# A change to a kernel

A Trainium2 kernel in raw Bass for eight cores. Each change is traced through the code before it is run; then its result is given, and at the end why.

## The inputs

The reference program's inputs, by name, type and shape, before any split over the cores:

~~~text
x: float32 [16, 56, 56, 384]
L0_conv_w_h: float32 [384, 384]
L0_conv_b_h: float32 [384]
L0_conv_w_c: float32 [384, 384]
L0_conv_b_c: float32 [384]
L0_conv_w_r1: float32 [384, 96]
L0_conv_b_r1: float32 [96]
L0_conv_w_r2: float32 [96, 1152]
L0_conv_b_r2: float32 [1152]
L0_conv_w_p: float32 [384, 384]
L0_conv_b_p: float32 [384]
~~~

## The kernel

This version passes the check below. Parts that the changes do not touch are left out, as marked.

~~~python
import numpy as np
import concourse.bass as bass
from concourse import mybir
from contextlib import ExitStack
WINDOW_W, WINDOW_C = 5, 20
LOW, HIGH = WINDOW_C // 2, WINDOW_C - WINDOW_C // 2 - 1
SHIFT_PERIOD = 8
SHIFTS = (-2, -1, 0, 1, 2, 1, 0, -1)
MOVED = tuple(r for r in range(SHIFT_PERIOD) if SHIFTS[r])
STILL = tuple(r for r in range(SHIFT_PERIOD) if not SHIFTS[r])
GROUPS = 32
EPS = 1e-5
TINY = 2.0 ** -63
P = 128
CORES = 8
ERF_TOP = (-2.72614225801306e-10, 2.77068142495902e-08, -2.10102402082508e-06, -5.69250639462346e-05,
           -7.34990630326855e-04, -2.95459980854025e-03, -1.60960333262415e-02)
ERF_LOW = (0.0, 0.0, -1.45660718464996e-05, -2.13374055278905e-04, -1.68282697438203e-03,
           -7.37332916720468e-03, -1.42647390514189e-02)
def geometry(shape):
    B, H, W, C = shape
    g = dict(B=B, H=H, W=W, C=C, KT=C // P, NPX=H * W, ROWS=8)
    g["PITCH"] = W + 2
    g["CHUNKS"] = H // g["ROWS"]
    g["CPX"] = g["ROWS"] * W
    return g
def edge_rows(C):
    KT, rows, at = C // P, [], 0
    for k in range(KT - 1):
        rows.append((k, P - LOW, LOW, at))
        at += LOW
    for k in range(1, KT):
        rows.append((k, 0, HIGH, at))
        at += HIGH
    return rows, at
def channel_slabs(C):
    KT, each = C // P, P // SHIFT_PERIOD
    def block(t, r):
        return [t * P + q * SHIFT_PERIOD + r for q in range(each)]
    last = [block(KT - 1, r) for r in MOVED]
    more = SHIFT_PERIOD - len(MOVED)
    slabs = [sum([block(t, r) for r in MOVED] + last[more * t:more * (t + 1)], []) for t in range(KT - 1)]
    rest = sum(last[more * (KT - 1):], [])
    return slabs, rest, [c for c in range(C) if c % SHIFT_PERIOD in STILL]
def constant_blob(g):
    C, KT, W, H = g["C"], g["KT"], g["W"], g["H"]
    blobs, at = ([], []), {}
    def put(name, a, blob=0):
        full = np.zeros((P, a.shape[1]), np.float32)
        full[:a.shape[0]] = a
        n = sum(b.shape[1] for b in blobs[blob])
        blobs[blob].append(full)
        at[name] = (n, n + a.shape[1])
# ... lines 54 to 70 left out
        edge = np.zeros((P, P))
# ... lines 72 to 93 left out
    def __init__(self, eng, sem, per_image, image):
        self.eng, self.sem, self.per, self.base, self.k = eng, sem, per_image, per_image * image, 0
    def __call__(self, ins):
        self.k += 1
        ins.then_inc(self.sem, 1)
    def settle(self):
        self.eng.wait_ge(self.sem, self.base + self.k)
    def then(self, ins):
        self(ins)
        self.settle()
    def end(self):
        assert self.k == self.per, (self.k, self.per)
def build(nc, g, at, xP, whT, whsT, wcT, w_p, w_r1, w_r2, vecs, blob, ones, outP):
    f32, f16, bf16 = mybir.dt.float32, mybir.dt.float16, mybir.dt.bfloat16
    ALU, ACT, AX = mybir.AluOpType, mybir.ActivationFunctionType, mybir.AxisListType
    B, H, W, C, KT, NPX = (g[k] for k in ("B", "H", "W", "C", "KT", "NPX"))
    ROWS, CHUNKS, CPX, PITCH = (g[k] for k in ("ROWS", "CHUNKS", "CPX", "PITCH"))
    assert B == 2
    CQ = w_r1.shape[1]
    BANK = 512
    HALO = 2 * W
    SLAB = ROWS * PITCH
    LEAD = WINDOW_W
    ROW = LEAD + SLAB
    WS = 64.0
    GM = KT * CHUNKS
    NF = 2 * KT
    SLOT = (0, 1, 2, 0, 1, 2, 1)
    SLOTS = 3
    USES = [SLOT.count(s) for s in range(SLOTS)]
    slabs, rest, still = channel_slabs(C)
    FULL, REST = len(slabs), len(rest)
    REST_K = 3 * REST
    NH = FULL * P + REST_K
    EACH = P // SHIFT_PERIOD
    STILL_AT, STILL_STEP = STILL[0], STILL[1] - STILL[0]
    XG0, XG1, XH, XA = 14, 14, 12, 10
    READS = ((0, 1, 2, 3, 4, 5, 6), (6, 5, 4, 0, 1, 2, 3))
    STAGED = (4, 5, 6)
    END = CHUNKS - 1
    LAST = CHUNKS * B - 1
    WIDE = END - 1
    EDGES, EDGE_N = edge_rows(C)
    LOWROW = P // 2
    EDGE_K = LOWROW + EDGE_N
# ... lines 139 to 141 left out
    with ctx:
        def sb(name, shape, dt=f32):
            return ctx.enter_context(nc.sbuf_tensor(name, shape, dt))
        def sem(name):
            return ctx.enter_context(nc.semaphore(name))
# ... lines 147 to 150 left out
        def part_of_arena(name):
            a = 0
            for other, n in parts.items():
                if other == name:
                    return arena[:, a:a + n]
                a += n
# ... lines 157 to 181 left out
        edge = sb("edge", [P, 2, 2, SLAB])
        def ratio_rows(flat):
            return flat.rearrange("p (t n) -> p t n", t=KT)
# ... lines 185 to 237 left out
        ps_md = ctx.enter_context(nc.psum_tensor("ps_md", [P, 4, BANK], f32))
        ps_nums = ctx.enter_context(nc.psum_tensor("ps_nums", [P, KT, BANK], f32))
# ... lines 240 to 243 left out
        ps_p = ctx.enter_context(nc.psum_tensor("ps_p", [P, BANK], f32))
        fold_ps = [*ps_num, *ps_den]
        spare_edge = sh[:, :, :, :].rearrange("p s k n -> p (s k n)")
        E_N = 2 * SLAB
        second = ratio_rows(spare_edge[:, 4 * E_N:4 * E_N + 2 * KT * ROW].bitcast(f32))
        def squares(done):
            return second if done >= CHUNKS and (done - CHUNKS) % 2 == 0 else xq
        def squares_last(done):
            return max((d + 1 for d in range(done) if squares(d) is squares(done)), default=0)
        buffers = [(sums[:, b, :, :, :], edge[:, b, :, :]) for b in range(2)]
        for b in range(2):
            a, e = (b + 1) * 2 * SLAB, b * 2 * E_N
            buffers.append((hl[:, :, :, a:a + 2 * SLAB].bitcast(f32).rearrange("p t q n -> p q t n"),
                            spare_edge[:, e:e + 2 * E_N].bitcast(f32).rearrange("p (q n) -> p q n", q=2)))
        def buffer(done):
            if done < CHUNKS:
                return buffers[2 if done == END else done % 2]
            return buffers[(3, 0, 1, 2)[(done - CHUNKS) % 4]]
        def window_sums(done):
            return buffer(done)[0][:, 0, :, :] if done < CHUNKS else image1_sums[done - CHUNKS]
        def last_use(done):
            return max((d for d in range(done) if buffer(d)[0] is buffer(done)[0]), default=None)
        def lent(t, start, n, parts=P):
            return x1_flat[0:parts, t * NPX + start:t * NPX + start + n]
        def by_tile(a):
            return a.rearrange("p (t n) -> p t n", t=KT)
        wh_in, wp_in = (by_tile(lent(n, 0, KT * C)) for n in range(2))
        wr1 = by_tile(lent(0, 2 * KT * C, KT * CQ))
        def k(name, parts=P):
            a, b = at[name]
            return cst[0:parts, a:b]
        def k16(name):
            a, b = at[name]
            return one16[:, a:b]
# ... lines 278 to 284 left out
        def rows_of(a, lead):
            return a[:, lead:lead + SLAB].rearrange("p (r w) -> p r w", w=PITCH)[:, :, 0:W]
        def high(a):
            return a.bitcast(bf16).rearrange("p (n h) -> p n h", h=2)[:, :, 1]
        def windows(a):
            return a.rearrange("p (r w) -> p r w", w=PITCH)[:, :, WINDOW_W // 2:WINDOW_W // 2 + W]
        def shifted(eng, slot, times):
            eng.wait_ge(s_sh[slot], 16 * len(MOVES) * times)
            eng.wait_ge(s_shr[slot], 16 * len(REST_MOVES) * times)
        def folded(c):
            return (REST_K if c == FULL else P), (KT + c if c < KT else c - KT)
        def staged(img, d):
            return img > 0 and d in STAGED
        def x_chunk(img, d, part):
            if staged(img, d):
                return stg[:, STAGED.index(d), :, part, :]
            return hl[:, :, part, HALO + d * CPX:HALO + (d + 1) * CPX]
        def x_loaded(img, c):
            return xin[:, c % 2, :, :] if img else first_x[c]
        def x1_rows(kt, c):
            return rows_of(x1[:, c, kt, :], LEAD)
        def ratio_tile(done, n):
            return rows_of(ratio(done)[:, n, :], LEAD)
        def ratio_all(done):
            return ratio(done)[:, :, LEAD:ROW].rearrange("p t (r w) -> p t r w", w=PITCH)[:, :, :, 0:W]
        def all_pixels(banks):
            return banks[:, :, 0:CPX].rearrange("p t (r w) -> p t r w", w=W)
        def pixels(bank):
            return bank.rearrange("p (r w) -> p r w", w=W)
        def ratio(done):
            return ratios[done % len(ratios)]
# ... lines 316 to 363 left out
        s_g = sem("gates_ready")
        s_gh = sem("gated_high_written")
        s_gl = sem("gated_low_written")
        s_gc = sem("w_c_gated")
        s_gz = sem("still_channels_added")
        s_b = sem("bias_product")
        s_br = sem("bias_ready")
        s_f = sem("fold_product")
        s_fd = sem("fold_diagonal")
        s_fh = sem("fold_high")
        s_fl = sem("fold_low")
        s_mm = sem("projected")
        s_yb = sem("mean_taken_off")
        s_me = sem("x1_written")
        s_st1 = sem("x1_stats_written")
        s_stc = sem("staged_copied")
        s_x1z = sem("x1_pads_cleared")
        s_rz = sem("ratio_pads_cleared")
        s_s = [sem(f"sums_written{b}") for b in range(B)]
        s_fix = sem("cut_sums_completed")
        s_q = sem("squares_written")
        s_qw = sem("square_sums_written")
        s_tap = sem("cut_windows_scaled")
        s_sq = sem("sums_squared")
        s_lo = sem("num_sums_low_written")
        s_e = [sem(f"edges_copied{b}") for b in range(2)]
        s_ep = [sem(f"edges_copied_by_pool{b}") for b in range(2)]
        s_el = sem("edges_low_written")
        s_den = sem("den_ready")
        s_num = sem("num_ready")
        s_ln = sem("log_written")
        s_rec = sem("reciprocal_written")
        s_rat = sem("ratio_written")
        s_st = [sem(f"x1_stored{c}") for c in range(CHUNKS)]
        s_acc = [sem(f"ratio_added{b}") for b in range(len(ratios))]
        s_out = sem("last_out_written")
        s_last = sem("last_out_stored")
        def den_bank(done, n):
            if done == LAST:
                return (ps_m[0], ps_p, ps_m[1])[n][:, 0:CPX]
            return (ps_dens[:, n, :] if done >= WIDE else ps_den[(KT * done + n) % 2])[:, 0:CPX]
        def logged(done, n):
            if done < WIDE:
                return KT * done + n
            return KT * WIDE + done - WIDE + (n if done == LAST else min(n, 1))
        def wait(eng, s, value):
            if value > 0:
                eng.wait_ge(s, value)
        ROUND_READ = ("read:0 read:1 read:2 read:3 read:4 read:5 read:6 moments0 lost norm0 pads hidden gate bias",)
        ROUND_FOLD = ("fold:0 late:5 fold:1 late:6 fold:2 fold:3 fold:4 fold:5",)
        ROUND_FIRST = (
            "project:0.0 keep:0.0 read:0 project:0.1 keep:0.1 project:0.2 keep:0.2 read:1",
            "project:1.0 keep:1.0 read:2 project:1.1 keep:1.1 project:1.2 keep:1.2 window:0@1",
            "project:2.0 keep:2.0 read:3 project:2.1 keep:2.1 project:2.2 keep:2.2 window:1@1",
            "project:3.0 keep:3.0 read:4 project:3.1 keep:3.1 read:5 project:3.2 keep:3.2",
            "project:4.0 keep:4.0 read:6 project:4.1 keep:4.1 moments0 lost project:4.2 keep:4.2",
            "project:5.0 keep:5.0 norm0 project:5.1 keep:5.1 project:5.2 keep:5.2 pads hidden",
            "project:6.0 keep:6.0 gate shift:2 project:6.1 keep:6.1 bias project:6.2 keep:6.2",
        )
        ROUND_BOTH = (
            "staged moments1 fold:0 fold:1 gather norm1 fold:2 fold:3 fold:4 fold:5 clear square:0 fix:0 project:0.0 keep:0.0 "
            "ssq:0 energy:0 project:0.1 keep:0.1 edges:0 low:0 square:1 fix:1 project:0.2 keep:0.2 ssq:1 energy:1 edge:0 "
            "edges:1 low:1 window:0@2 project:1.0 keep:1.0 project:1.1 keep:1.1 project:1.2 keep:1.2 window:1@2",
        ) + tuple(
            f"tile:{c}.0 tile:{c}.1 tile:{c}.2 window:{c + 2} fix:{c + 2} square:{c + 2} quotient:{c}.0 quotient:{c}.1 "
            f"quotient:{c}.2 edge:{c + 1} project:{c + 2}.0 keep:{c + 2}.0 project:{c + 2}.1 keep:{c + 2}.1 ssq:{c + 2} energy:{c + 2} "
            f"edges:{c + 2} project:{c + 2}.2 keep:{c + 2}.2 add:{c} low:{c + 2} "
            + (f"window:{c + 2}@2" if c < END - 3 else f"window:{END} fix:{END} square:{END}")
            for c in range(END - 2)) + (
            f"project:{END}.0 keep:{END}.0 energy:{END} project:{END}.1 keep:{END}.1 ssq:{END} window:{END - 1}@2 "
            f"project:{END}.2 keep:{END}.2 edge:{END - 1} edges:{END}",)
        A, Z = END - 2, END - 1
        ROUND_LAST = (
            f"moments1 tile:{A}.0@1 quotient:{A}.0@1 tile:{A}.1@1 gather norm1 fix:0 square:0 quotient:{A}.1@1 "
            f"tile:{A}.2@1 ssq:0 energy:0 edges:0 quotient:{A}.2@1 edge:{END}@1 add:{A}@1 dens:{Z}@1 nums:{Z}@1 square:1 "
            f"logs:{Z}@1 fix:1 window:{END} ratio:{Z}@1 edge:0 ssq:1 energy:1 edges:1 add:{Z}@1 dens:{END}@1 nums:{END}@1 "
            f"logs:{END}@1 ratio:{END}@1 add:{END}@1 fix:2 square:2",
        ) + tuple(f"dens:{c} " + (f"ahead:{END} " if c == END - 1 else "")
                  + f"nums:{c} logs:{c} energy:{c + 2} edge:{c + 1} ssq:{c + 2} edges:{c + 2} ratio:{c} add:{c} "
                  f"fix:{c + 3} square:{c + 3}" for c in range(CHUNKS))
        BY_CHUNK = ("add", "ahead", "low", "square", "window", "fix", "ssq", "energy", "edges", "edge", "tile", "quotient", "dens", "nums", "logs", "ratio")
        def items(words, i):
            for word in " ".join(words).split():
                word, _, img = word.partition("@")
                what, _, at_ = word.partition(":")
                c, _, n = at_.partition(".")
                c, n = int(c or 0), int(n or 0)
                if what not in BY_CHUNK or c < CHUNKS:
                    yield (what, c, n), int(img or i)
        def rounds(do):
            for words, i in ((ROUND_READ, -1), (ROUND_FOLD, 0), (ROUND_FIRST, 0), (ROUND_BOTH, 1), (ROUND_LAST, 2)):
                for it, img in items(words, i):
                    do(it, img)
        BY_POOL = (0, 1, 2, 4)
        LATE = (5, 6)
        LAST_SLAB = [name for name in at if name.startswith("slab")][-1]
        block = ctx.enter_context(nc.Block())
        def shift(eng, i, c, moves, ready):
            same = [d for d in range(CHUNKS) if SLOT[d] == SLOT[c]]
            prev = [d for d in same if d < c]
            if prev:
                eng.wait_ge(s_mm, GM * i + KT * (prev[-1] + 1))
            elif i:
                eng.wait_ge(s_mm, GM * (i - 1) + KT * (same[-1] + 1))
            for place, row, parts, tiles, src_parts in moves:
                a = HALO + c * CPX - SHIFTS[place] * W
                eng.dma_start(sh[row:row + EACH, SLOT[c], parts, 2:2 + CPX],
                              hl[place:P:SHIFT_PERIOD, tiles, src_parts, a:a + CPX]).then_inc(ready[SLOT[c]], 16)
        MOVES, REST_MOVES = [], []
        for j, place in enumerate(MOVED):
            MOVES.append((place, j * EACH, slice(0, 2 * FULL), slice(0, FULL), slice(0, 2)))
            slab, more = divmod(j, SHIFT_PERIOD - len(MOVED))
            if slab < FULL:
                MOVES.append((place, (len(MOVED) + more) * EACH, slice(2 * slab, 2 * slab + 2), FULL, slice(0, 2)))
            else:
                for copy, part in enumerate((0, 0, 1)):
                    REST_MOVES.append((place, copy * REST + more * EACH, 2 * FULL, FULL, part))
        def shifts(eng, what, c, n, i, moves, ready):
            if what == "moments0" and i < 0:
                eng.wait_ge(s_pf, CHUNKS)
                eng.wait_ge(s_pl, len(BY_POOL))
                shift(eng, 0, 1, moves, ready)
            elif what == "pads":
                eng.wait_ge(s_pad, i + 2)
                shift(eng, i + 1, 0, moves, ready)
                if i < 0:
                    shift(eng, 0, 2, moves, ready)
            elif what == "shift":
                eng.wait_ge(s_pf, CHUNKS * (i + 2))
                shift(eng, i + 1, c, moves, ready)
            elif what == "staged":
                shift(eng, i, 1, moves, ready)
            elif what == "project" and n == KT - 1:
                for d in [d for d in range(c + 1, CHUNKS) if SLOT[d] == SLOT[c]][:1]:
                    if i:
                        eng.wait_ge(s_stc, 16 * len(STAGED))
                    shift(eng, i, d, moves, ready)
        def copy_edges(eng, i, c, rows, copied):
            done = CHUNKS * (i - 1) + c
            if i == B:
                eng.wait_ge(s_zero, 3 + 1 + 2)
            elif c == END:
                eng.wait_ge(s_zero, 3 + 1)
            wait(eng, s_el, done - 1)
            eng.wait_ge(s_sq, done + 1)
            eng.wait_ge(s_tap, done + 1)
            for kt, first, count, row in rows:
                eng.dma_start(buffer(done)[1][row:row + count, :, :],
                              buffer(done)[0][first:first + count, :, kt, :]).then_inc(copied[done % 2], 16)
        @block.sync
        def _(sp):
            def load_x(c):
                sp.dma_start(first_x[c], x_v[0, READS[0][c]]).then_inc(s_x0[c], 16)
            def load_w(dst, src, ready):
                sp.dma_start(dst, src.rearrange("(t p) n -> p t n", p=P)).then_inc(ready, 16)
            def load_ones(first, last, ready):
                a, b = at[first][0], at[last][1]
                sp.dma_start(one16[:, a:b].bitcast(f32), ones[:, a // 2:b // 2]).then_inc(ready, 16)
            for c in range(4):
                load_x(c)
            load_w(wh_in, whT, s_w)
            load_w(wr1, w_r1, s_w)
            load_x(4)
            small = at["small"][1]
            sp.dma_start(cst[:, 0:small], blob[:, 0:small]).then_inc(s_const, 16)
            sp.dma_start(vec[:, :], vecs).then_inc(s_vec, 16)
            for c in range(5, CHUNKS):
                load_x(c)
            load_ones("group00", LAST_SLAB, s_one)
            load_w(wc[:, :, :], wcT, s_wc)
            sp.dma_start(wr2, w_r2.rearrange("p (s n) -> p s n", s=3)).then_inc(s_w2, 16)
            load_w(wp_in, w_p, s_wp)
            load_w(wh[:, :, :], whsT, s_ws)
            sp.dma_start(cst[:, small:], blob[:, small:]).then_inc(s_big, 16)
            load_ones("band", f"edge{KT - 1}", s_edge)
            def do(it, i):
                what, c, n = it
                if what == "read" and i >= 0 and c + 2 < CHUNKS:
                    img = i + 1
                    sp.wait_ge(s_pf, CHUNKS * img + c + 1)
                    sp.dma_start(xin[:, c % 2, :, :], x_v[img, READS[img][c + 2]]).then_inc(s_x[c % 2], 16)
                elif what == "fold" and i == 0 and c == NF - 1:
                    sp.wait_ge(s_f, NF)
                    for r in range(2):
# ... lines 548 to 553 left out
                elif what == "edges":
                    copy_edges(sp, i, c, EDGES if i < B else EDGES[0::2], s_e)
                elif what == "ratio" and CHUNKS * (i - 1) + c == LAST:
                    for kt in range(KT):
                        sp.wait_ge(s_out, kt + 1)
                        sp.dma_start(out_v[i - 1, c][:, kt, :],
                                     ratio(CHUNKS * (i - 1) + c)[:, kt, :]).then_inc(s_last, 16)
                elif what == "keep" and n == KT - 1 and (i, c) != (B - 1, CHUNKS - 1):
                    sp.wait_ge(s_me, GM * i + KT * (c + 1))
                    sp.wait_ge(s_x1z, 2)
# ... lines 564 to 566 left out
            for c in range(CHUNKS):
                sp.wait_ge(s_st[c], 16 * (B if c < CHUNKS - 1 else B - 1))
            for b in range(len(ratios)):
                sp.wait_ge(s_acc[b], 16 * len(range(b, CHUNKS * B - 1, len(ratios))))
            sp.wait_ge(s_last, 16 * KT)
        @block.gpsimd
        def _(pool):
            def clear_pads(a, done):
                nc.gpsimd.memset(a[:, :, 0:LEAD], 0.0).then_inc(done, 1)
                nc.gpsimd.memset(a[:, :, LEAD:ROW].rearrange("p m (r w) -> p m r w", w=PITCH)[:, :, :, W:PITCH],
                                 0.0).then_inc(done, 1)
            nc.gpsimd.memset(tinyc[:, :], TINY).then_inc(s_zero, 1)
            nc.gpsimd.memset(xq[:, :, :], 0.0).then_inc(s_zero, 1)
            nc.gpsimd.memset(edge[:, :, :, :], 0.0).then_inc(s_zero, 1)
            def do(it, i):
                what, c, n = it
                if what == "moments1" and i == B:
                    pool.wait_ge(s_mm, GM * B)
                    for free in (second, buffers[3][1]):
                        nc.gpsimd.memset(free, 0.0).then_inc(s_zero, 1)
                elif what == "project" and (i, c, n) == (1, END - 2, 0):
                    pool.wait_ge(s_mm, GM + KT * (END - 2))
                    nc.gpsimd.memset(buffers[2][1], 0.0).then_inc(s_zero, 1)
                elif what == "clear":
                    pool.wait_ge(s_mm, GM)
                    pool.wait_ge(s_f, NF * B)
                    pool.wait_ge(s_stc, 16 * len(STAGED))
                    for r in ratios:
                        clear_pads(r, s_rz)
                elif what == "edges" and i == B:
                    copy_edges(pool, i, c, EDGES[1::2], s_ep)
                elif what == "add" and CHUNKS * (i - 1) + c < LAST:
                    done = CHUNKS * (i - 1) + c
                    pool.wait_ge(s_rat, KT * (done + 1))
                    pool.wait_ge(s_st[c], 16 * i)
                    pool.dma_start(out_v[i - 1, c], ratio(done), accum_op=ALU.add).then_inc(s_acc[done % len(ratios)], 16)
                elif what == "read" and i < 0:
                    if c in BY_POOL:
                        pool.wait_ge(s_hi, c + 1)
                        nc.gpsimd.tensor_tensor(x_chunk(0, READS[0][c], 1), first_x[c], x_chunk(0, READS[0][c], 0),
                                                ALU.subtract).then_inc(s_pl, 1)
                elif what == "gate" and i < 0:
                    pool.wait_ge(s_sR, 3)
                    pool.wait_ge(s_wlo, 1)
                    clear_pads(x1[:, :, :, :].rearrange("p c t n -> p (c t) n"), s_x1z)
                shifts(pool, what, c, n, i, REST_MOVES, s_shr)
            rounds(do)
        def rstd_start(act, s_v, s_l, s_r, var, lnv, rs, i):
            act.wait_ge(s_v, i + 1)
            nc.scalar.activation(lnv[:, :], var[:, :], ACT.Ln).then_inc(s_l, 1)
            act.wait_ge(s_l, i + 1)
            nc.scalar.activation(rs[:, :], lnv[:, :], ACT.Exp, scale=-0.5).then_inc(s_r, 1)
        @block.scalar
        def _(act):
            nc.scalar.preload_act_table_set("natural_log_exp_and_others")
            def branch(s, dst, f):
                act.wait_ge(s_sR, 1 + 2 * s)
                nc.scalar.activation(dst[:, :, :], by_tile(ps_num[s][:, 0:KT * CQ]), ACT.Copy,
                                     scale=f).then_inc(s_rw, 1)
            def do(it, i):
                what, c, n = it
                if what == "norm0":
                    img = i + 1
                    rstd_start(act, s_v0, s_l0, s_r0, var0, lnv0, rs0, img)
                elif what == "pads":
                    img = i + 1
                    act.wait_ge(s_padv, img + 1)
                    if img:
                        act.wait_ge(s_mm, GM * i + KT)
# ... lines 636 to 668 left out
                elif what == "fold":
                    if c < KT:
                        act.wait_ge(s_f, NF * i + c + 1)
                    else:
                        act.wait_ge(s_fd, KT * i + c - KT + 1)
                    n, q = folded(c)
                    nc.scalar.activation(w16[0:n, i, c, 0, :], fold_ps[c % len(fold_ps)][0:n, 0:C], ACT.Copy,
                                         scale=rsw[0:n, q:q + 1]).then_inc(s_fh, 1)
                elif what == "read":
                    img, d = i + 1, READS[i + 1][c]
                    if img:
                        act.wait_ge(s_x[c % 2], 16 * (c // 2 + 1))
                    else:
                        act.wait_ge(s_x0[c], 16)
                    if img and c == 0:
                        act.wait_ge(s_pl, len(BY_POOL))
                        act.wait_ge(s_late, len(LATE))
                        act.wait_ge(s_pf, CHUNKS)
                    if img and not staged(img, d):
                        act.wait_ge(s_mm, GM * i + KT * (d + 1))
                        for e in ((0, 1) if d == 0 else (d + 1,)):
                            nth = sum(1 for f in range(e) if SLOT[f] == SLOT[e])
                            shifted(act, SLOT[e], (USES[SLOT[e]] * i + nth + 1))
                    nc.scalar.copy(x_chunk(img, d, 0), x_loaded(img, c)).then_inc(s_hi, 1)
                    if i < 0 and c == CHUNKS - 1:
                        branch(0, r_h, 2.0)
                elif what == "keep":
                    m = KT * c + n
                    act.wait_ge(s_mm, GM * i + m + 1)
                    if c == 0:
# ... lines 699 to 701 left out
                        act.wait_ge(s_yb, KT * i + n + 1)
                    if n == 0 and i:
                        act.wait_ge(s_st[c], 16)
                    if i:
                        act.wait_ge(s_s[0], KT * c + n + 1)
                        act.wait_ge(s_q, KT * c + n + 1)
                    a = 1 if c == 0 else 0
                    nc.scalar.activation(x1_rows(n, c), pixels(ps_m[m % 2][:, a:a + CPX]), ACT.Identity,
                                         bias=yb[:, n:n + 1], scale=1.0 / WS,
# ... lines 711 to 714 left out
                elif what == "square":
                    done = CHUNKS * (i - 1) + c
                    act.wait_ge(s_c1, XG1 * i)
                    wait(act, s_qw, KT * squares_last(done))
                    if done == CHUNKS:
                        act.wait_ge(s_zero, 3 + 1 + 2)
# ... lines 721 to 734 left out
                elif what == "tile":
# ... lines 736 to 738 left out
                    if n == 0:
                        if done == 0:
                            act.wait_ge(s_rz, len(ratios) * 2)
                        wait(act, s_acc[done % len(ratios)], 16 * (done // len(ratios)))
                    r = ratio_tile(done, n)
                    nc.scalar.activation(r, pixels(den_bank(done, n)), ACT.Ln, bias=tinyc[:, :],
# ... lines 745 to 767 left out
        def newton(step, var, rs, tmp):
            step.then(nc.vector.tensor_tensor(tmp[:, :], rs[:, :], rs[:, :], ALU.mult))
            step.then(nc.vector.scalar_tensor_tensor(tmp[:, :], var[:, :], -0.5, tmp[:, :], ALU.mult, ALU.mult))
            step.then(nc.vector.scalar_tensor_tensor(rs[:, :], tmp[:, :], 1.5, rs[:, :], ALU.add, ALU.mult))
        @block.vector
        def _(dve):
            chains = {}
            def bias_sum():
                dve.wait_ge(s_vec, 16)
                nc.vector.tensor_scalar(bias2[:, :], cols[:, 0, :], 2.0, None, ALU.mult).then_inc(s_sRc, 1)
                dve.wait_ge(s_sRc, 1)
                nc.vector.tensor_tensor(bias2[:, :], bias2[:, :], cols[:, 1, :], ALU.add).then_inc(s_sRc, 1)
            def setup():
                dve.wait_ge(s_sR, 2)
                nc.vector.tensor_tensor(hconst[:, :], hc_ps, br1[:, :], ALU.add).then_inc(s_sRc, 1)
                dve.wait_ge(s_sRc, 3)
            def in_parts(step, mp):
                halves = high(mp[:, :, :, :].rearrange("p t k s -> p (t k s)")).rearrange(
                    "p (t k s) -> p t k s", k=3, s=2)
                step.then(nc.vector.tensor_tensor(mp[:, :, 1, :], mp[:, :, 0, :], halves[:, :, 0, :], ALU.subtract))
                return nc.vector.tensor_tensor(mp[:, :, 2, :], mp[:, :, 1, :], halves[:, :, 1, :], ALU.subtract)
            def joined(step, gs, ps, share):
                step.then(nc.vector.tensor_reduce(gs[:, :, :], ps.rearrange("p m (k s) -> p m s k", s=2), AX.X,
                                                  ALU.add))
                step.then(nc.vector.tensor_scalar(gs[:, :, :], gs[:, :, :], share, None, ALU.mult))
            def moments(step, st, mp, tmp):
                for kt in range(KT):
                    ins = nc.vector.bn_aggr(mp[:, kt, 0, :], st[:, kt, :, :].rearrange("p c s -> p (c s)"))
                step.then(ins)
                step.then(nc.vector.tensor_tensor(tmp[:, 0:KT], mp[:, :, 0, 0], mp[:, :, 0, 0], ALU.mult))
                step.then(nc.vector.tensor_tensor(mp[:, :, 0, 1], mp[:, :, 0, 1], tmp[:, 0:KT], ALU.add))
            def do(it, i):
                what, c, n = it
                if what == "read":
                    img, d, m = i + 1, READS[i + 1][c], CHUNKS * (i + 1) + c
                    src = x_loaded(img, c)
                    if m == CHUNKS - 1:
                        bias_sum()
                    dve.wait_ge(*((s_x[c % 2], 16 * (c // 2 + 1)) if img else (s_x0[c], 16)))
                    for kt in range(KT):
                        ins = nc.vector.bn_stats(st0[:, kt, d, :], src[:, kt, :])
# ... lines 809 to 831 left out
                elif what == "norm0":
                    img = i + 1
                    step = chains["x"]
                    dve.wait_ge(s_g0, img + 1)
                    wait(dve, s_br, img)
                    joined(step, gs0, stat_ps, GROUPS / C)
                    step.then(nc.vector.tensor_tensor(var0[:, :], gs0[:, :, 0], gs0[:, :, 0], ALU.mult))
# ... lines 839 to 841 left out
                    step.then(nc.vector.tensor_tensor(hx[:, 1, :], mp0[:, :, 0, 0], gs0[:, 0:KT, 0], ALU.subtract))
                    nc.vector.tensor_tensor(padv[:, :, 1], gs0[:, :, 0], padv[:, :, 0], ALU.subtract).then_inc(s_padv, 1)
                    step.then(nc.vector.tensor_tensor(hx[:, 0, :], hx[:, 1, :], lost[:, :], ALU.subtract))
                    step.then(nc.vector.scalar_tensor_tensor(hx[:, 0, :], gs0[:, 0:KT, 0], k("lost_share"),
# ... lines 846 to 859 left out
                elif what == "hidden":
# ... lines 861 to 882 left out
                    if i < 0:
                        dve.wait_ge(s_whi, 1)
                        nc.vector.scalar_tensor_tensor(wp16[:, :, 1, :], wp_in, WS, wp16[:, :, 0, :], ALU.mult,
                                                       ALU.subtract).then_inc(s_wlo, 1)
                elif what == "late":
                    dve.wait_ge(s_hi, c + 1)
                    nc.vector.tensor_tensor(x_chunk(0, READS[0][c], 1), first_x[c], x_chunk(0, READS[0][c], 0),
                                            ALU.subtract).then_inc(s_late, 1)
                elif what == "gate":
                    step = Steps(dve, s_ca, XA, i + 1)
# ... lines 893 to 895 left out
                    nc.vector.tensor_tensor(al[:, :, :], al[:, :, :], mx[:, :].unsqueeze(2).to_broadcast([P, KT, 3]),
                                            ALU.subtract).then_inc(s_am, 1)
                    dve.wait_ge(s_ae, i + 2)
                    step(nc.vector.tensor_reduce(sm[:, :], al[:, :, :], AX.X, ALU.add))
# ... lines 900 to 911 left out
                    for kt in range(KT):
                        dve.wait_ge(s_gh, NF * (i + 1) + kt + 1)
                        nc.vector.scalar_tensor_tensor(gated_h[:, kt, 1, :], wh[:, kt, 0:NH], gA[:, kt:kt + 1],
                                                       gated_h[:, kt, 0, :], ALU.mult, ALU.subtract).then_inc(s_gl, 1)
                    for kt in range(KT):
                        dve.wait_ge(s_gc, KT * (i + 1) + kt + 1)
# ... lines 918 to 920 left out
                    for kt in range(KT):
                        dve.wait_ge(s_gh, NF * (i + 1) + KT + kt + 1)
                        nc.vector.tensor_tensor(gated_c[:, kt, 1, :], wcg[:, kt, :], gated_c[:, kt, 0, :],
                                                ALU.subtract).then_inc(s_gl, 1)
                elif what == "bias":
                    dve.wait_ge(s_b, i + 2)
                    wait(dve, s_yb, KT * (i + 1))
                    nc.vector.tensor_reduce(bsum[:, :], b_ps, AX.X, ALU.add).then_inc(s_bs, 1)
                    dve.wait_ge(s_bs, 2 * (i + 1) + 1)
# ... lines 930 to 933 left out
                elif what == "fold":
# ... lines 935 to 943 left out
                    n, q = folded(c)
                    a, b, part = (REST, 2 * REST, 0) if c == FULL else (0, n, 1)
                    nc.vector.scalar_tensor_tensor(w16[a:b, i, c, part, :], m[a:b, 0:C], rsw[a:b, q:q + 1],
                                                   w16[a:b, i, c, 0, :], ALU.mult, ALU.subtract).then_inc(s_fl, 1)
                elif what == "moments1":
                    j = i - 1
# ... lines 950 to 955 left out
                elif what == "norm1":
# ... lines 957 to 960 left out
                    step.then(nc.vector.tensor_tensor(var1[:, :], gs1[:, :, 0], gs1[:, :, 0], ALU.mult))
                    step.then(nc.vector.tensor_tensor(var1[:, :], gs1[:, :, 1], var1[:, :], ALU.subtract))
                    nc.vector.tensor_scalar(var1[:, :], var1[:, :], 0.0, EPS, ALU.max, ALU.add).then_inc(s_v1, 1)
                    dve.wait_ge(s_r1, j + 1)
# ... lines 965 to 972 left out
                elif what == "window":
# ... lines 974 to 985 left out
                    for kt in range(KT):
                        dve.wait_ge(s_me, GM * (i - 1) + KT * c + kt + 1)
                        nc.vector.tensor_tensor_scan(window_sums(done)[:, kt, :], x1[:, c, kt, LEAD:ROW],
                                                     x1[:, c, kt, 0:SLAB], 0.0, ALU.add,
                                                     ALU.subtract).then_inc(s_s[i - 1], 1)
                elif what == "fix":
                    done = CHUNKS * (i - 1) + c
# ... lines 993 to 1000 left out
                elif what == "energy":
                    done = CHUNKS * (i - 1) + c
                    if i == B:
                        dve.wait_ge(s_mm, GM * B)
                        if last_use(done) is not None:
                            dve.wait_ge(s_num, KT * (last_use(done) + 1))
                    for kt in range(KT):
                        dve.wait_ge(s_q, KT * done + kt + 1)
                        nc.vector.tensor_tensor_scan(buffer(done)[0][:, 1, kt, :], squares(done)[:, kt, LEAD:ROW],
                                                     squares(done)[:, kt, 0:SLAB], 0.0, ALU.add,
                                                     ALU.subtract).then_inc(s_qw, 1)
                    dve.wait_ge(s_qw, KT * (done + 1))
                    cut = buffer(done)[0][:, 1, :, :].rearrange("p t (r w) -> p t r w", w=PITCH)
                    for side in range(2):
                        a = WINDOW_W // 2 + side * (W - 2)
                        ins = nc.vector.tensor_tensor(
                            cut[:, :, :, a:a + 2], cut[:, :, :, a:a + 2],
                            k("taps")[:, 2 * side:2 * side + 2].unsqueeze(1).unsqueeze(1).to_broadcast(
                                [P, KT, ROWS, 2]), ALU.mult)
                    ins.then_inc(s_tap, 1)
                elif what == "low":
                    done = CHUNKS * (i - 1) + c
                    dve.wait_ge(s_sq, done + 1)
                    dve.wait_ge(s_fl, NF * B)
                    S = buffer(done)[0][:, 0, :, :].rearrange("p t n -> p (t n)")
                    nc.vector.tensor_tensor(low[done % 2].rearrange("p t n -> p (t n)"), S, high(S),
                                            ALU.subtract).then_inc(s_lo, 1)
                elif what == "edge":
                    done = CHUNKS * (i - 1) + c
                    both = [d for d in range(done % 2, done + 1, 2)]
                    later = [d for d in both if d >= CHUNKS]
                    dve.wait_ge(s_e[done % 2], 16 * (len(EDGES) * (len(both) - len(later)) + len(EDGES[0::2]) * len(later)))
                    wait(dve, s_ep[done % 2], 16 * len(EDGES[1::2]) * len(later))
                    up, down = (buffer(done)[1][a:a + LOWROW, :, :].rearrange("p q n -> p (q n)") for a in (0, LOWROW))
                    nc.vector.tensor_tensor(high(down), up, high(up), ALU.subtract).then_inc(s_el, 1)
                elif what == "quotient":
                    m = KT * (CHUNKS * (i - 1) + c) + n
                    dve.wait_ge(s_num, m + 1)
                    dve.wait_ge(s_rec, m + 1)
                    r = ratio_tile(CHUNKS * (i - 1) + c, n)
                    nc.vector.scalar_tensor_tensor(r, pixels(ps_num[n][:, 0:CPX]), TINY, r, ALU.add,
                                                   ALU.mult).then_inc(s_rat, 1)
                elif what == "ratio":
                    done = CHUNKS * (i - 1) + c
                    if done < LAST:
                        dve.wait_ge(s_num, KT * (done + 1))
                        dve.wait_ge(s_rec, logged(done, KT))
                    for n in range(KT):
                        if done == LAST:
                            dve.wait_ge(s_num, KT * done + n + 1)
                            dve.wait_ge(s_rec, logged(done, n + 1))
                        r = ratio_tile(done, n)
                        nc.vector.scalar_tensor_tensor(r, pixels(ps_num[n][:, 0:CPX]), TINY, r, ALU.add,
                                                       ALU.mult).then_inc(s_rat, 1)
                        if done == LAST:
                            dve.wait_ge(s_rat, KT * done + n + 1)
                            nc.vector.tensor_tensor(r, r, x1_rows(n, c), ALU.add).then_inc(s_out, 1)
            rounds(do)
        @block.tensor
        def _(pe):
            def group_moments(dst, mp, kinds):
                for q, (kind, m) in enumerate((kind, m) for kind in kinds for m in range(KT)):
                    near = [t for t in range(KT) if f"{kind}{t}{m}" in at]
                    for t in near:
                        last = nc.tensor.matmul(dst[:, q, :], k16(f"{kind}{t}{m}"),
                                                high(mp[:, t, :, :].rearrange("p k s -> p (k s)")),
                                                start=(t == near[0]), stop=(t == near[-1]))
                return last
            def branch(s, src):
                for n in range(KT):
                    for t in range(KT):
                        last = nc.tensor.matmul(ps_num[s][:, n * CQ:(n + 1) * CQ], src[:, t, n * P:(n + 1) * P],
                                                wr1[:, t, :], start=(t == 0), stop=(t == KT - 1))
                last.then_inc(s_sR, 1)
            def bank(done, n, q):
                return den_bank(done, n) if q else ps_num[n][:, 0:CPX]
            def own_channels(done, n, q):
                m = KT * done + n
                if done < WIDE and q:
                    wait(pe, s_ln, m - 1)
                elif done < WIDE:
                    wait(pe, s_rat, m - KT + 1)
                S = buffer(done)[0]
                if done < CHUNKS - 1 and q == 0:
                    nc.tensor.matmul(bank(done, n, q), k16("band"), windows(high(S[:, q, n, :])), start=True, stop=False)
                    nc.tensor.matmul(bank(done, n, q), k16("band"), windows(low[done % 2][:, n, :]), start=False,
                                     stop=False)
                else:
                    nc.tensor.matmul(bank(done, n, q), k("band32"), windows(S[:, q, n, :]), start=True, stop=False)
            def near_channels(done, n, q):
                edges = buffer(done)[1]
                nc.tensor.matmul(bank(done, n, q), k16(f"edge{n}")[0:EDGE_K, :], windows(high(edges[0:EDGE_K, q, :])),
                                 start=False, stop=True).then_inc(s_den if q else s_num, 1)
            def keep_busy(times, a):
                for _ in range(times):
                    nc.tensor.matmul(ps_m[0][:, 0:CPX], a[:, 0:P], a[:, P:P + CPX], start=True, stop=True)
            pe.wait_ge(s_w, 16 * 2)
            branch(0, wh_in)
            keep_busy(14, high(x1_flat[:, 0:P + CPX]))
            pe.wait_ge(s_sRc, 2)
            for t in range(KT):
# ... lines 1102 to 1105 left out
            def do(it, i):
# ... lines 1107 to 1116 left out
                elif what == "hidden":
                    pe.wait_ge(s_hx, i + 2)
                    pe.wait_ge(s_rw, 2)
                    for s, r in enumerate((r_h, r_c)):
                        for t in range(KT):
                            last = nc.tensor.matmul(h_ps, r[:, t, :], hx[:, s, t:t + 1],
                                                    start=(s == 0 and t == 0), stop=(s == 1 and t == KT - 1))
                    last.then_inc(s_h, 1)
                    if i < 0:
# ... lines 1126 to 1136 left out
                elif what == "bias":
                    pe.wait_ge(s_wlo, 1)
                    pe.wait_ge(s_ca, XA * (i + 2))
                    for m in range(KT):
                        for t in range(KT):
                            for part in range(2):
                                last = nc.tensor.matmul(b_ps[:, m, :], wp16[:, t, part, m * P:(m + 1) * P], u16[:, t, :],
                                                        start=(t == 0 and part == 0), stop=(t == KT - 1 and part == 1))
                    last.then_inc(s_b, 1)
                elif what == "fold":
                    s, kt = c // KT, c % KT
                    pe.wait_ge(s_wlo, 1)
                    pe.wait_ge(s_gl, NF * i + KT * (s + 1))
                    wait(pe, s_fl, NF * i + max(0, c - len(fold_ps) + 1))
                    left, (rows_n, _) = (gated_h, gated_c)[s], folded(c)
                    terms = [(t, lp, rp) for t in range(KT) for lp, rp in ((0, 0), (0, 1), (1, 0))]
# ... lines 1153 to 1157 left out
                elif what == "project":
                    m = KT * c + n
                    wait(pe, s_me, GM * i + m - 1)
                    if n == 0:
                        nth = sum(1 for e in range(c) if SLOT[e] == SLOT[c])
# ... lines 1163 to 1167 left out
                            pe.wait_ge(s_late, len(LATE))
                        if c == STAGED[0]:
                            wait(pe, s_stc, 16 * len(STAGED) * i)
                    e = 1 if c == 0 else 0
                    a = HALO + c * CPX
                    terms = [(f, wpart, xpart) for f in range(NF) for wpart, xpart in ((0, 0), (1, 0), (0, 1))
                             if f != FULL or wpart == xpart]
                    for t, (f, wpart, xpart) in enumerate(terms):
                        if m == 0 and wpart == xpart:
                            pe.wait_ge(s_fl, NF * i + f + 1)
                        k_rows, _ = folded(f)
                        rhs = (sh[0:k_rows, SLOT[c], 2 * f + xpart, 2 - e:2 + CPX] if f < KT
                               else hl[:, f - KT, xpart, a - e:a + CPX])
                        last = nc.tensor.matmul(ps_m[m % 2][:, 0:CPX + e], w16[0:k_rows, i, f, wpart, n * P:(n + 1) * P],
                                                rhs, start=(t == 0), stop=(t == len(terms) - 1))
                    last.then_inc(s_mm, 1)
                elif what == "tile":
                    done = CHUNKS * (i - 1) + c
                    if n == 0:
                        pe.wait_ge(s_sq, done + 1)
                        pe.wait_ge(s_tap, done + 1)
                        if done < CHUNKS - 1:
                            pe.wait_ge(s_lo, done + 1)
                        if done == 0:
                            pe.wait_ge(s_fl, NF * B)
                            pe.wait_ge(s_big, 16)
                            pe.wait_ge(s_edge, 16)
                        pe.wait_ge(s_el, done + 1)
                    for q in (1, 0):
                        own_channels(done, n, q)
                        near_channels(done, n, q)
                elif what == "dens":
                    done = CHUNKS * (i - 1) + c
                    pe.wait_ge(s_tap, done + 1)
                    if done == WIDE:
                        pe.wait_ge(s_me, GM * B)
                    if done < LAST:
                        pe.wait_ge(s_ln, logged(done, 0))
                        for n in range(KT):
                            own_channels(done, n, 1)
                        pe.wait_ge(s_el, done + 1)
                        for n in range(KT):
                            near_channels(done, n, 1)
                    else:
                        pe.wait_ge(s_el, done + 1)
                        for n in range(KT - 1):
                            near_channels(done, n, 1)
                        pe.wait_ge(s_ln, logged(done, 0))
                        own_channels(done, KT - 1, 1)
                        near_channels(done, KT - 1, 1)
                elif what == "ahead":
                    pe.wait_ge(s_tap, LAST + 1)
                    for n in range(KT - 1):
                        own_channels(LAST, n, 1)
                elif what == "nums":
                    done = CHUNKS * (i - 1) + c
                    pe.wait_ge(s_sq, done + 1)
                    pe.wait_ge(s_rat, KT * done)
                    if done < CHUNKS - 1:
                        pe.wait_ge(s_lo, done + 1)
                    if done == LAST:
                        for n in range(KT):
                            own_channels(done, n, 0)
                            near_channels(done, n, 0)
                    else:
                        for n in range(KT):
                            own_channels(done, n, 0)
                        for n in range(KT):
                            near_channels(done, n, 0)
            rounds(do)
def kernel(x, L0_conv_w_h, L0_conv_b_h, L0_conv_w_c, L0_conv_b_c, L0_conv_w_r1, L0_conv_b_r1, L0_conv_w_r2,
           L0_conv_b_r2, L0_conv_w_p, L0_conv_b_p):
# ... lines 1240 to 1242 left out
    B, H, W, C = x.shape
# ... lines 1244 to 1262 left out
    args = {name: nc.dram_tensor(f"in_{name}", a.shape, mybir.dt.from_np(a.dtype), kind="ExternalInput").ap()
            for name, a in cores[0].items()}
    row = WINDOW_W + g["ROWS"] * g["PITCH"]
    args["outP"] = nc.dram_tensor("out_xP", (per, n, P, KT * row), mybir.dt.float32, kind="ExternalOutput").ap()
    build(nc, g, at, **args)
    arrays = [{f"in_{name}": a for name, a in one.items()} for one in cores]
    done = run_bass_kernel_spmd(nc, arrays, core_ids=list(range(CORES))).results
# ... lines 1270 to 1273 left out
~~~

## The check

Each version is built for the chip and then run in the instruction-level simulator with its race detector on. The run must end, and the outputs must be finite and agree with the reference within bounds. A version can fail by a data race, a semaphore race, a deadlock, NaN or inf, wrong values, a read of memory that it has not written, or a refusal by the build. The simulator fills memory that was never written with NaN and refuses most reads of bytes that still belong to an earlier tile.

## Change 1, to the kernel above

~~~diff
--- before.py
+++ after.py
@@ -388,6 +388,7 @@
         s_lo = sem("num_sums_low_written")
         s_e = [sem(f"edges_copied{b}") for b in range(2)]
         s_ep = [sem(f"edges_copied_by_pool{b}") for b in range(2)]
+        s_elp = sem("edges_low_written_by_pool")
         s_el = sem("edges_low_written")
         s_den = sem("den_ready")
         s_num = sem("num_ready")
@@ -398,6 +399,13 @@
         s_acc = [sem(f"ratio_added{b}") for b in range(len(ratios))]
         s_out = sem("last_out_written")
         s_last = sem("last_out_stored")
+        def by_pool(done):
+            return CHUNKS < done < LAST
+        def low_ready(eng, done):
+            if by_pool(done):
+                eng.wait_ge(s_elp, done - CHUNKS)
+            else:
+                eng.wait_ge(s_el, min(done, CHUNKS + 1) + 1)
         def den_bank(done, n):
             if done == LAST:
                 return (ps_m[0], ps_p, ps_m[1])[n][:, 0:CPX]
@@ -504,7 +512,8 @@
                 eng.wait_ge(s_zero, 3 + 1 + 2)
             elif c == END:
                 eng.wait_ge(s_zero, 3 + 1)
-            wait(eng, s_el, done - 1)
+            if done > 1:
+                low_ready(eng, done - 2)
             eng.wait_ge(s_sq, done + 1)
             eng.wait_ge(s_tap, done + 1)
             for kt, first, count, row in rows:
@@ -605,6 +614,14 @@
                         pool.wait_ge(s_hi, c + 1)
                         nc.gpsimd.tensor_tensor(x_chunk(0, READS[0][c], 1), first_x[c], x_chunk(0, READS[0][c], 0),
                                                 ALU.subtract).then_inc(s_pl, 1)
+                elif what == "edge" and by_pool(CHUNKS * (i - 1) + c):
+                    done = CHUNKS * (i - 1) + c
+                    both = [d for d in range(done % 2, done + 1, 2)]
+                    later = [d for d in both if d >= CHUNKS]
+                    pool.wait_ge(s_e[done % 2], 16 * (len(EDGES) * (len(both) - len(later)) + len(EDGES[0::2]) * len(later)))
+                    wait(pool, s_ep[done % 2], 16 * len(EDGES[1::2]) * len(later))
+                    up, down = (buffer(done)[1][a:a + LOWROW, :, :].rearrange("p q n -> p (q n)") for a in (0, LOWROW))
+                    nc.gpsimd.tensor_tensor(high(down), up, high(up), ALU.subtract).then_inc(s_elp, 1)
                 elif what == "gate" and i < 0:
                     pool.wait_ge(s_sR, 3)
                     pool.wait_ge(s_wlo, 1)
@@ -1025,7 +1042,7 @@
                     S = buffer(done)[0][:, 0, :, :].rearrange("p t n -> p (t n)")
                     nc.vector.tensor_tensor(low[done % 2].rearrange("p t n -> p (t n)"), S, high(S),
                                             ALU.subtract).then_inc(s_lo, 1)
-                elif what == "edge":
+                elif what == "edge" and not by_pool(CHUNKS * (i - 1) + c):
                     done = CHUNKS * (i - 1) + c
                     both = [d for d in range(done % 2, done + 1, 2)]
                     later = [d for d in both if d >= CHUNKS]
@@ -1192,7 +1209,7 @@
                             pe.wait_ge(s_fl, NF * B)
                             pe.wait_ge(s_big, 16)
                             pe.wait_ge(s_edge, 16)
-                        pe.wait_ge(s_el, done + 1)
+                        low_ready(pe, done)
                     for q in (1, 0):
                         own_channels(done, n, q)
                         near_channels(done, n, q)
@@ -1205,11 +1222,11 @@
                         pe.wait_ge(s_ln, logged(done, 0))
                         for n in range(KT):
                             own_channels(done, n, 1)
-                        pe.wait_ge(s_el, done + 1)
+                        low_ready(pe, done)
                         for n in range(KT):
                             near_channels(done, n, 1)
                     else:
-                        pe.wait_ge(s_el, done + 1)
+                        low_ready(pe, done)
                         for n in range(KT - 1):
                             near_channels(done, n, 1)
                         pe.wait_ge(s_ln, logged(done, 0))
~~~

### Trace

1. The hunks in order.
 - Hunk 1: adds semaphore `s_elp`.
 - Hunk 2: adds `by_pool(done)` = `CHUNKS < done < LAST`, and `low_ready`, which selects `s_elp` or `s_el`.
 - Hunk 3: in `copy_edges`, `wait(eng, s_el, done - 1)` becomes `low_ready(eng, done - 2)` for `done > 1`.
 - Hunk 4: GpSimd gains an `edge` branch that waits on `s_e` and `s_ep`, reads `up` (partitions 0 to 63), writes `high(down)` (64 to 127) and increments `s_elp`.
 - Hunk 5: VectorE skips those dones.
 - Hunks 6 and 7: the three TensorE waits on `s_el` become `low_ready`.

2. Numbers. `READS` has 7 entries, so CHUNKS is 7. With B = 2, LAST is 13, END is 6 and WIDE is 5. `SLOT` and the three-column bank tuple fit KT = 3. `by_pool` is true for dones 8 to 12. VectorE makes edges 0 to 7 and 13, so `s_el` ends at 9; GpSimd makes five, so `s_elp` ends at 5.

3. Do the counts in `low_ready` match?
 - Done 0: `s_el` >= 1.
 - Done 7: min(7, 8) + 1 = 8, the eighth VectorE edge.
 - Done 8: `s_elp` >= 1. Done 12: `s_elp` >= 5.
 - Done 13: min(13, 8) + 1 = 9, the ninth VectorE edge.

 In `copy_edges`, done 2 asks `s_el` >= 1, done 9 asks 8, done 10 asks `s_elp` >= 1 and done 13 asks 4. All are reachable and each names exactly the edge meant.

4. Does GpSimd meet its items in an order that can block? In `ROUND_LAST` its queue is: the memsets, edges:0, add:4@1, edges:1, add:5@1, add:6@1. Then per c it is edge:c+1, edges:c+2, add:c.
 - First trip: edge:1 (done 8) needs the copies of edges:1, which SP and GpSimd issued earlier. edges:2 (done 9) needs `s_el` >= 8, from VectorE edge:0 in the head.
 - Trip c = 1: edge:2 (done 9) follows add:0, which needs `s_rat` 24 from ratio:0. That needs nums:0 and logs:0, and dens:0 asks only `s_el` 8. edges:3 (done 10) asks `s_elp` 1, already produced by the same queue.
 - Trip c = 4: edge:5 (done 12) precedes edges:6 (done 13), which asks `s_elp` 4, from edge:4 at c = 3.
 - Trip c = 5: edge:6 belongs to VectorE. TensorE dens:5 wants `s_elp` 5, issued at c = 4 after add:3.

 No item waits on a later one of its own queue.

5. Is there a cycle across engines? TensorE dens:c+1 needs GpSimd edge:c+1. That sits behind add:c-1, which needs ratio:c-1, and ratio:c-1 needs nums:c-1, before dens:c+1. VectorE energy:6 (done 13) needs `s_num` for `last_use` 9 (buffer index (13-7)%4 = 2 and (9-7)%4 = 2), so 30. It runs at c = 4, after nums:2 on TensorE. energy:5 (done 12) needs 27 for done 8, at c = 3. If logs:c waits for an earlier add through `s_acc`, that add sits behind edge:c at worst. The copies of edge:c come from the previous trip, so the chain still goes backward only. The lines of `logs` are left out.

6. Do the waits on `s_e` and `s_ep` have unambiguous increments? `EDGES` has (k = 0, 1 low) and (k = 1, 2 high), so 4 rows; each half is 2.
 - Done 8: `both` is 0, 2, 4, 6, 8 and `later` is 8, so `s_e[0]` >= 16*(16+2) = 288 and `s_ep[0]` >= 32.
 - The next increments of parity 0 come from done 10, on SP and GpSimd, behind `s_elp` >= 1. That is raised by the instruction after those waits.
 - Done 9's copies wait `s_el` 8, raised after VectorE's wait for done 7.
 - Done 13's copies wait `s_elp` 4, raised after GpSimd's waits for done 11.

 The full counts are waited for, as the Trainium skill's DMA page requires for landed data. No foreign increment can fill a count.

7. Who writes the bytes that GpSimd reads? The copies fill rows 0 to 37 (10+10+9+9); rows 38 to 63 of `up` hold the zeros of the memsets. These are earlier GpSimd instructions, and the Trainium skill's GPSIMD page says consecutive Pool instructions are no barrier between cores. Reading 0 to 63 and writing 64 to 127 crosses cores, so an ordering wait is needed. `copy_edges` at i == B has `eng.wait_ge(s_zero, 3 + 1 + 2)`, and GpSimd runs it at edges:0 before any `edge`. Six is the full count: 3 at the start, 1 for `buffers[2][1]`, 2 at moments1. Closed for all four buffers.

8. Does the GpSimd write hit bytes still read by TensorE? Done 8 uses `buffers[0]`, last used at done 4. GpSimd waited `s_tap` >= 9 in edges:1; that comes from energy(8), which waited `s_num` >= 15 for done 4. The TensorE page says matmuls complete in program order, so the den reads of done 4 are finished too. Done 9 follows 5, done 10 follows 6 and done 11 follows 7, each by the same chain. Done 12 follows 8: energy(12) waited 27. VectorE's old write to `down` is behind TensorE's wait on `s_el`, hence ordered as well.

9. What did VectorE lose by not waiting on `s_e` for dones 8 to 12? Those waits also protected `buffer(done)[0]`, the DMA source. energy(12) overwrites the source of done 8's copies. It waits `s_num` 27, which TensorE reaches only after `s_elp` >= 1, after GpSimd's waits on both copy semaphores. fix:5 (done 12) comes earlier, at the end of c = 2, but after ratio:2, whose wait on `s_num` 30 gives the same order. fix:4 (done 11) follows ratio:1 (27) and its buffer's last use is 7. fix:6 (done 13) follows ratio:3 (33) and its last use is 9. fix's own lines are left out, but the order holds without them.

10. Do copies overwrite `up` while GpSimd reads it? Done 12's copies write `buffers[0][1]`, read by edge 8. They wait `s_elp` >= 3, above edge 8's 1. Done 13's wait 4, above edge 9's 2. Closed. TensorE's own reads of done 8 are closed by `s_tap` 13.

11. Are the operands legal on GpSimd? All are in SBUF, none in PSUM. The mix is fp32 `up`, bf16 `high(up)` and bf16 output at a 4-byte step from a 2-byte offset, which meets element alignment. The shapes are [64, 2*SLAB] on each. Both inputs start at partition 0 and the output at 64. The Trainium skill gives core k its own 16 partitions but also speaks of a Pool instruction reading partitions another core wrote; it does not rule on different input and output starts. This stays a residual risk. Dim 0 steps one row throughout, and the ALU subtract of mixed dtypes has a GpSimd precedent in the `read` branch.

12. Do names and branches resolve? `by_pool` differs from `BY_POOL`; `wait`, `LOWROW` and `buffer` are in scope. No earlier `elif` in GpSimd's `do` catches `edge`. One more semaphore joins the list. Hidden lines using `s_el` for dones above 7 cannot be excluded, but every printed consumer was converted.

13. Weighing. Counts, queue order and transitive orders all close. The riskiest access is GpSimd reading memset rows and freshly copied rows, closed by the `s_zero` wait in `copy_edges` together with `pool.wait_ge(s_e[...])` and the `s_ep` wait. The reuse of `down` is closed by the `s_tap` wait. What remains is the partition shift on GpSimd and the unseen lines. The forecast is that the version passes.

Verdict before the run: it passes the check (chance of passing: 83 in 100).

### Result

The version passed the check. It also gave the right result on a Trainium2 chip.

## Why change 1 passed

A near version failed with a semaphore race:

~~~text
SemaphoreRace: DVE (I-2100) increments semaphore 189:edges_low_written from 13 to 14 and is not ordered after PE (I-3473)'s wait for it >= 13, which can be met by Pool (I-611) (incremented it to 13) and also by this update: on hardware the wait may pass after either.
~~~

From that version to this one:

~~~diff
--- before.py
+++ after.py
@@ -389,4 +389,5 @@
         s_e = [sem(f"edges_copied{b}") for b in range(2)]
         s_ep = [sem(f"edges_copied_by_pool{b}") for b in range(2)]
+        s_elp = sem("edges_low_written_by_pool")
         s_el = sem("edges_low_written")
         s_den = sem("den_ready")
@@ -401,4 +402,9 @@
         def by_pool(done):
             return CHUNKS < done < LAST
+        def low_ready(eng, done):
+            if by_pool(done):
+                eng.wait_ge(s_elp, done - CHUNKS)
+            else:
+                eng.wait_ge(s_el, min(done, CHUNKS + 1) + 1)
         def den_bank(done, n):
             if done == LAST:
@@ -507,5 +513,6 @@
             elif c == END:
                 eng.wait_ge(s_zero, 3 + 1)
-            wait(eng, s_el, done - 1)
+            if done > 1:
+                low_ready(eng, done - 2)
             eng.wait_ge(s_sq, done + 1)
             eng.wait_ge(s_tap, done + 1)
@@ -615,5 +622,5 @@
                     wait(pool, s_ep[done % 2], 16 * len(EDGES[1::2]) * len(later))
                     up, down = (buffer(done)[1][a:a + LOWROW, :, :].rearrange("p q n -> p (q n)") for a in (0, LOWROW))
-                    nc.gpsimd.tensor_tensor(high(down), up, high(up), ALU.subtract).then_inc(s_el, 1)
+                    nc.gpsimd.tensor_tensor(high(down), up, high(up), ALU.subtract).then_inc(s_elp, 1)
                 elif what == "gate" and i < 0:
                     pool.wait_ge(s_sR, 3)
@@ -1203,5 +1210,5 @@
                             pe.wait_ge(s_big, 16)
                             pe.wait_ge(s_edge, 16)
-                        pe.wait_ge(s_el, done + 1)
+                        low_ready(pe, done)
                     for q in (1, 0):
                         own_channels(done, n, q)
@@ -1216,9 +1223,9 @@
                         for n in range(KT):
                             own_channels(done, n, 1)
-                        pe.wait_ge(s_el, done + 1)
+                        low_ready(pe, done)
                         for n in range(KT):
                             near_channels(done, n, 1)
                     else:
-                        pe.wait_ge(s_el, done + 1)
+                        low_ready(pe, done)
                         for n in range(KT - 1):
                             near_channels(done, n, 1)
~~~

The place most easily broken is the count that tells TensorE a low part is ready, since VectorE and GpSimd now both produce low parts.

In the near version both raised `s_el`. GpSimd's edge for done 12 took it from 12 to 13, and `dens` for done 12 waited for `done + 1` = 13. VectorE's edge for done 13 needs that chunk's copies, and these waited for `wait(eng, s_el, done - 1)`, only 12. GpSimd issued its half of those copies after edge 12 in its own queue, but nothing held VectorE's increment behind TensorE's wait or behind the completion of GpSimd's edge 12, which is what the message reports: either increment can meet the wait for 13.

The passing version gives GpSimd its own count: `.then_inc(s_elp, 1)`, with `low_ready` asking for `done - CHUNKS`. Done 12 waits for `s_elp` 5, which GpSimd alone raises. `s_el` now goes from 8 to 9 at done 13. The waits for 8 come before that: TensorE's through `s_num`, which VectorE's `ratio` for done 7 awaits, and those of both copy queues through the copies of done 13 that VectorE's edge awaits.

The rule comes from the message: where one engine's increment is meant to meet a wait, another engine's increment that is ordered neither after the wait nor after the increments it counts must not be able to meet it too.

The trace in hindsight. The forecast was right. Step 3 decided it, with correct counts, but it never said that each of the two semaphores has a single engine that raises it. Two engines on one semaphore, with the second one's increment ordered neither after the wait nor after the increments it counts, was the near version's danger.

Step 7 is false in "Reading 0 to 63 and writing 64 to 127 crosses cores": counted from each operand's start, cores 0 to 3 serve both. An order after the memsets is still needed, because the 128-partition memsets wrote 64 to 127 with cores 4 to 7.

The result settles step 11's doubt about different starts. Step 5's remark on `logs` and step 12's on hidden `s_el` users rested on left-out lines; the pass met no fault there.

To carry over. When part of a series of increments moves to a second engine, check for every wait that the next increment by the other engine is ordered after it or after the increments it counts; if it is ordered after neither, give each producer its own semaphore and recount the waits.
